# A change to a kernel

A Trainium2 kernel in raw Bass. Each change is traced through the code before it is run; then its result is given, and at the end why.

## The kernel

This version passes the check below. Parts that the changes do not touch are left out, as marked.

~~~python
from contextlib import ExitStack
import concourse.bass as bass
from concourse import mybir
ALU = mybir.AluOpType
ACT = mybir.ActivationFunctionType
AX = mybir.AxisListType
F32 = mybir.dt.float32
F32R = mybir.dt.float32r
I32 = mybir.dt.int32
P = 128
HEADS = 8
EPS = 1e-5
MASKED = -1000000.0
LOWEST = -3.0e38
RSQRT_MAGIC = 0x5F3759DF
NEWTON = 3
NEWTON_OPS = 4
def block(nc, x, cond, mask, ln_w, ln_b, Wq, bq, Wk, bk, Wv, bv, W_emb, b_emb, ln2_w, ln2_b, W_out, b_out, out):
    B, S, D = x.shape
    TE = cond.shape[1]
    T = S // P
    C = D // P
    DH = D // HEADS
    HC = P // DH
    KE = TE // P
    ME = 2 * D // P
# ... lines 27 to 30 left out
    with ExitStack() as ctx:
        def sb(name, shape, dt=F32):
            return ctx.enter_context(nc.sbuf_tensor(name, shape, dt))
        def sem(name):
            return ctx.enter_context(nc.semaphore(name))
        bank = [ctx.enter_context(nc.psum_tensor(f"bank{n}", [P, 512], F32)) for n in range(8)]
        K_BANKS = [0, 1]
        QV_BANKS = [2, 3, 4, 5]
        KT_BANKS = [0, 1]
        YT_BANKS = [6, 7]
        QT_BANKS = [2, 3]
        ATT_BANK = 0
        XT_BANKS = [4, 5]
        O_BANKS = [0, 1]
        Y_BANKS = [1, 2, 3, 6]
        LAST_O_BANKS = [2, 3, 4, 5]
        COLS_BANK, COND_T_BANK, BIAS_COL_BANK, BIAS_ROW_BANK = 0, 1, 7, 6
        EMB_BANK = 7
        ident = sb("ident", [P, P])
        head_block = sb("head_block", [P, HC, DH])
        ones = sb("ones", [P, P], F32R)
        wk_raw = sb("wk_raw", [P, C, D])
        wk_hi, wk_lo = sb("wk_hi", [P, C, D], F32R), sb("wk_lo", [P, C, D], F32R)
        wqv_raw = sb("wqv_raw", [P, C, 2 * D])
        wqv_hi, wqv_lo = sb("wqv_hi", [P, C, 2 * D], F32R), sb("wqv_lo", [P, C, 2 * D], F32R)
        wo_raw = sb("wo_raw", [P, C, D])
        wo_hi, wo_lo = sb("wo_hi", [P, C, D], F32R), sb("wo_lo", [P, C, D], F32R)
        vectors = [("ln_w", ln_w, C), ("ln_b", ln_b, C), ("bk", bk, C), ("ln2_w", ln2_w, C), ("ln2_b", ln2_b, C),
                   ("b_emb", b_emb, ME)]
        VR = sum(rows for _, _, rows in vectors)
        vec_rows, vec_cols = sb("vec_rows", [VR, P]), sb("vec_cols", [P, VR])
        col, at = {}, 0
        for name, _, rows in vectors:
            col[name] = vec_cols[:, at:at + rows]
            at += rows
        ln_w_col, ln_b_col, bk_in, ln2_w_col, ln2_b_col, b_emb_col = (
            col[name] for name in ("ln_w", "ln_b", "bk", "ln2_w", "ln2_b", "b_emb"))
        bk_col = sb("bk_col", [P, C])
        bqv_in = sb("bqv_in", [1, 2 * D])
        bqv_row = sb("bqv_row", [1, 2 * D])
        bqv_parts = sb("bqv_parts", [P, 2 * D], F32R)
        bo_all = sb("bo_all", [P, D])
        w_emb = sb("w_emb", [P, KE, 2 * D])
        cond_sb, cond_tanh, cond_silu2 = sb("cond_sb", [B, TE]), sb("cond_tanh", [B, TE]), sb("cond_silu2", [B, TE])
        cond_T = sb("cond_T", [P, KE, B])
        emb_T = sb("emb_T", [P, ME, B])
        half_gain, half_shift = sb("half_gain", [P, C, B]), sb("half_shift", [P, C, B])
        mod_scale, mod_shift = sb("mod_scale", [P, C, B]), sb("mod_shift", [P, C, B])
# ... lines 79 to 81 left out
        stats1, mv1, var1, rstd1, newt1 = (sb("stats1", [P, T, 6]), sb("mv1", [P, T, 2]), sb("var1", [P, T]),
                                           sb("rstd1", [P, T]), sb("newt1", [P, T]))
# ... lines 84 to 100 left out
        h_hi, h_lo = sb("h_hi", [P, C, S], F32R), sb("h_lo", [P, C, S], F32R)
        last_h_hi, last_h_lo = sb("last_h_hi", [P, C, S], F32R), sb("last_h_lo", [P, C, S], F32R)
        x_in, half_x_in, mask_in, stored = sem("x_in"), sem("half_x_in"), sem("mask_in"), sem("stored")
        cond_in, wk_in, wqv_in, wo_in, rows_in, bias_rows_in, emb_in, maskcol_in, bo_in = (
            sem("cond_in"), sem("wk_in"), sem("wqv_in"), sem("wo_in"), sem("rows_in"), sem("bias_rows_in"), sem("emb_in"),
            sem("maskcol_in"), sem("bo_in"))
        ident_zero, ident_ready, consts_ready = sem("ident_zero"), sem("ident_ready"), sem("consts_ready")
        cols_mm, cols_ready = sem("cols_mm"), sem("cols_ready")
        w_hi_ready, w_lo_ready, newton_step = sem("w_hi_ready"), sem("w_lo_ready"), sem("newton_step")
        bias_col_mm, bias_row_mm, bias_step, bias_ready = (
            sem("bias_col_mm"), sem("bias_row_mm"), sem("bias_step"), sem("bias_ready"))
        cond_tanh_ready, cond_silu_ready, cond_T_mm, cond_T_ready, emb_mm, emb_step, mod_ready = (
            sem("cond_tanh_ready"), sem("cond_silu_ready"), sem("cond_T_mm"), sem("cond_T_ready"), sem("emb_mm"),
            sem("emb_step"), sem("mod_ready"))
        xT_mm, k_mm, qv_mm, kT_mm, qT_mm, att_mm, y_mm, yT_mm, o_mm = (
            sem("xT_mm"), sem("k_mm"), sem("qv_mm"), sem("kT_mm"), sem("qT_mm"), sem("att_mm"), sem("y_mm"),
# ... lines 117 to 127 left out
        mask_ready, newton1_step, rstd1_ready, newton2_step, rstd2_ready, yhat_ready, h_lo_ready, x_biased = (
            sem("mask_ready"), sem("newton1_step"), sem("rstd1_ready"), sem("newton2_step"), sem("rstd2_ready"),
            sem("yhat_ready"), sem("h_lo_ready"), sem("x_biased"))
# ... lines 131 to 133 left out
        def await_then(eng, semaphore, value):
            eng.wait_ge(semaphore, value)
            eng.sem_inc(passed, 1)
        @program.sync
        def _(sp):
            def load_x(n):
                sp.dma_start(x_all[:, bass.ds(n, 1)].rearrange("p a t d -> p (a t d)"),
                             x_rows[bass.ds(n, 1)].rearrange("a p n -> (a p) n")).then_inc(x_in, 16)
            def load_mask(n):
                sp.dma_start(mask_raw[:], mask_rows[bass.ds(n, 1)].broadcast_to([P, S])).then_inc(mask_in, 16)
            def store(n):
                sp.wait_ge(out_ready, n * C + C)
                sp.dma_start(out_rows[bass.ds(n, 1)].rearrange("a p n -> (a p) n"),
                             x_all[:, bass.ds(n, 1)].rearrange("p a t d -> p (a t d)")).then_inc(stored, 16)
            half = T // 2
            for b, arrived in enumerate((half_x_in, x_in)):
                sp.dma_start(x_all[:, 0, b * half:(b + 1) * half, :].rearrange("p t d -> p (t d)"),
                             x_rows[0][:, b * half * D:(b + 1) * half * D]).then_inc(arrived, 16)
            row = 0
            for _, vector, rows in vectors:
                sp.dma_start(vec_rows[row:row + rows, :], vector.rearrange("(c p) -> c p", p=P)).then_inc(rows_in, 16)
                row += rows
            sp.dma_start(wk_raw[:], Wk.rearrange("(c p) n -> p c n", p=P)).then_inc(wk_in, 16)
            sp.dma_start(wqv_raw[:, :, 0:D], Wq.rearrange("(c p) n -> p c n", p=P)).then_inc(wqv_in, 16)
            sp.dma_start(wqv_raw[:, :, D:2 * D], Wv.rearrange("(c p) n -> p c n", p=P)).then_inc(wqv_in, 16)
            sp.dma_start(bqv_in[:, 0:D], bq.rearrange("(a d) -> a d", a=1)).then_inc(bias_rows_in, 16)
            sp.dma_start(bqv_in[:, D:2 * D], bv.rearrange("(a d) -> a d", a=1)).then_inc(bias_rows_in, 16)
            load_mask(0)
            sp.dma_start(mask_col[:], mask.rearrange("b (p t) o -> p b (t o)", t=T)).then_inc(maskcol_in, 16)
            sp.dma_start(bo_all[:], b_out.rearrange("(a d) -> a d", a=1).broadcast_to([P, D])).then_inc(bo_in, 16)
            sp.wait_ge(x_in, 16)
            load_x(1)
            sp.dma_start(w_emb[:], W_emb.rearrange("(k p) n -> p k n", p=P)).then_inc(emb_in, 16)
            sp.dma_start(wo_raw[:], W_out.rearrange("(c p) n -> p c n", p=P)).then_inc(wo_in, 16)
            sp.wait_ge(mask_ready, 1)
            load_mask(1)
            with sp.Fori(2, B) as n:
                sp.wait_ge(x_in, n * 16)
                load_x(n)
            sp.wait_ge(mask_ready, 2)
            load_mask(2)
            with sp.Fori(3, B) as n:
                sp.wait_ge(mask_ready, n)
                load_mask(n)
                store(n - 3)
            for n in range(B - 3, B - 1):
                store(n)
            for b in range(2):
                sp.wait_ge(out_ready, C * (B - 1) + b + 1)
                tiles = slice(b * T // 2, (b + 1) * T // 2)
                sp.dma_start(out_rows[B - 1][:, tiles.start * D:tiles.stop * D],
                             x_all[:, B - 1, tiles].rearrange("p t d -> p (t d)")).then_inc(stored, 16)
            sp.wait_ge(stored, 16 * (B + 1))
        @program.tensor
        def _(pe):
            def split_product(out_ap, stationary, moving, last=None, before=None):
                for c in range(C):
                    if before is not None:
                        before(c)
                    s_hi, s_lo = stationary(c)
                    m_hi, m_lo = moving(c)
                    nc.tensor.matmul(out_ap, lhsT=s_hi, rhs=m_hi, start=c == 0, stop=False)
                    nc.tensor.matmul(out_ap, lhsT=s_hi, rhs=m_lo, start=False, stop=False)
                    ins = nc.tensor.matmul(out_ap, lhsT=s_lo, rhs=m_hi, start=False, stop=c == C - 1 and last is None)
                if last is not None:
                    if before is not None:
                        before(C)
                    ins = nc.tensor.matmul(out_ap, lhsT=last[0], rhs=last[1], start=False, stop=True)
                return ins
            def tokens(t):
                return slice(t * P, (t + 1) * P)
            def channels(c):
                return slice(c * P, (c + 1) * P)
            def first_transpose_x():
                for t in range(T):
                    pe.wait_ge(xhat_ready, t + 1)
                    for c in range(C):
                        ins = nc.tensor.transpose(bank[XT_BANKS[c]][:, tokens(t)], xhat[:, t, channels(c)], ident[:])
                        if t == T - 1:
                            ins.then_inc(xT_mm, 1)
            def transpose_x(n):
                pe.wait_ge(xhat_ready, n * T + T)
                for c in range(C):
                    for t in range(T):
                        ins = nc.tensor.transpose(bank[XT_BANKS[c]][:, tokens(t)], xhat[:, t, channels(c)], ident[:])
                    ins.then_inc(xT_mm, 1)
            def project_k(n):
                pe.wait_ge(xT_lo_ready, n * C + C)
                for m in range(C):
                    if m == 1:
                        pe.wait_ge(y_ready, n * T - T + 1)
                    split_product(bank[K_BANKS[m]][:, :],
                                  lambda c: (wk_hi[:, c, channels(m)], wk_lo[:, c, channels(m)]),
                                  lambda c: (xT_hi[:, c, :], xT_lo[:, c, :])).then_inc(k_mm, 1)
            def first_project_k_hi():
                for m in range(C):
                    for c in range(C):
                        if m == 0:
                            pe.wait_ge(xT_hi_ready, c + 1)
                        for w in (wk_hi, wk_lo):
                            nc.tensor.matmul(bank[K_BANKS[m]][:, :], lhsT=w[:, c, channels(m)], rhs=xT_hi[:, c, :],
                                             start=c == 0 and w is wk_hi, stop=False)
            def first_project_k_lo():
                pe.wait_ge(xT_lo_ready, C)
                for m in range(C):
                    for c in range(C):
                        ins = nc.tensor.matmul(bank[K_BANKS[m]][:, :], lhsT=wk_hi[:, c, channels(m)],
                                               rhs=xT_lo[:, c, :], start=False, stop=c == C - 1)
                    ins.then_inc(k_mm, 1)
            def project_qv(n, t, first):
                def await_bias(c):
                    if c == C:
                        pe.wait_ge(bias_ready, 1)
                if not first and t < 2:
                    pe.wait_ge(y_ready, n * T - T + t + 2)
                split_product(bank[QV_BANKS[t]][:, :],
                              lambda c: (xT_hi[:, c, tokens(t)], xT_lo[:, c, tokens(t)]),
                              lambda c: (wqv_hi[:, c, :], wqv_lo[:, c, :]),
                              last=(ones[:], bqv_parts[:]), before=await_bias if first and t == 0 else None).then_inc(qv_mm, 1)
            def transpose_k(n, out):
                if out:
                    pe.wait_ge(out_ready, n * C - C)
                pe.wait_ge(k_exp_ready, n * C + C)
                for t in range(T):
# ... lines 258 to 260 left out
                    if t % 2 == 1:
                        ins.then_inc(kT_mm, 1)
            def transpose_y(n, first=False):
                if first:
                    pe.wait_ge(emb_step, 1)
                pe.wait_ge(yhat_ready, n * T + T)
                for c in range(C):
# ... lines 268 to 277 left out
            def attend_k_v(n):
# ... lines 279 to 285 left out
                ins.then_inc(att_mm, 1)
            def attend_q(n, first):
                pe.wait_ge(qT_ready, n * C + C)
                for t in range(T):
# ... lines 290 to 303 left out
            def project_out(n):
                pe.wait_ge(h_lo_ready, n * C + C)
                pe.wait_ge(k_masked, n * C + 3 * C)
                for b in range(2):
                    project_out_half(b)
# ... lines 309 to 329 left out
            def bias_columns():
                pe.wait_ge(wk_in, 16)
                for m in range(C):
                    for c in range(C):
                        ins = nc.tensor.matmul(bank[BIAS_COL_BANK][:, m:m + 1], lhsT=wk_raw[:, c, channels(m)],
                                               rhs=ln_b_col[:, c:c + 1], start=c == 0, stop=c == C - 1)
                ins.then_inc(bias_col_mm, 1)
            def bias_row():
                pe.wait_ge(wqv_in, 32)
                for c in range(C):
                    ins = nc.tensor.matmul(bank[BIAS_ROW_BANK][0:1, :], lhsT=ln_b_col[:, c:c + 1],
                                           rhs=wqv_raw[:, c, :], start=c == 0, stop=c == C - 1)
                ins.then_inc(bias_row_mm, 1)
            def transpose_cond():
                pe.wait_ge(cond_silu_ready, 1)
                for k in range(KE):
                    ins = nc.tensor.transpose(bank[COND_T_BANK][:, k * B:(k + 1) * B], cond_silu2[:, k * P:(k + 1) * P],
                                              ident[0:B, 0:B])
                ins.then_inc(cond_T_mm, 1)
            def embed(m):
                pe.wait_ge(emb_in, 16)
                for k in range(KE):
                    ins = nc.tensor.matmul(bank[EMB_BANK][:, m * B:(m + 1) * B], lhsT=w_emb[:, k, m * P:(m + 1) * P],
                                           rhs=cond_T[:, k, :], start=k == 0, stop=k == KE - 1)
                ins.then_inc(emb_mm, 1)
            def step(i, number=2, last=False):
                first, second = number == 0, number == 1
                for t in range(T):
                    if t == 2 and number >= 2:
                        project_out(i - 2)
                    project_qv(i, t, first)
                    if second:
                        embed(t)
                transpose_k(i, number >= 2)
                if not first:
                    transpose_y(i - 1, second)
                transpose_q(i)
                attend_k_v(i)
                if not last:
                    transpose_x(i + 1)
                attend_q(i, first)
                if not last:
                    project_k(i + 1)
            pe.wait_ge(ident_ready, 1)
            pe.wait_ge(rows_in, 16 * len(vectors))
            nc.tensor.transpose(bank[COLS_BANK][:, 0:VR], vec_rows[:], ident[0:VR, 0:VR]).then_inc(cols_mm, 1)
            pe.wait_ge(cols_ready, 1)
            transpose_cond()
            first_transpose_x()
            pe.wait_ge(w_lo_ready, 1)
            pe.wait_ge(cond_T_ready, 1)
            first_project_k_hi()
            bias_row()
            bias_columns()
            first_project_k_lo()
            pe.wait_ge(w_lo_ready, 2)
            step(0, number=0)
            step(1, number=1)
            with pe.Fori(2, B - 1) as i:
# ... lines 389 to 396 left out
        def _(dve):
            def average(n, stats, mv, step_sem):
                await_then(dve, step_sem, n * 4 + 1)
                for t in range(T):
                    ins = nc.vector.bn_aggr(mv[:, t, :], stats[:, t, :])
                ins.then_inc(step_sem, 1)
            def add_eps(n, mv, var, step_sem):
                dve.wait_ge(step_sem, n * 4 + 2)
                nc.vector.tensor_scalar(var[:], mv[:, :, 1], EPS, None, ALU.add).then_inc(step_sem, 1)
            def halve_bits(n, var, bits, step_sem):
                dve.wait_ge(step_sem, n * 4 + 3)
                nc.vector.tensor_scalar(bits[:], var[:].bitcast(I32), 1, None, ALU.logical_shift_right).then_inc(step_sem, 1)
            def guess(n, bits, rstd, step_sem, seed_sem):
                dve.wait_ge(step_sem, n * 4 + 4)
                nc.vector.tensor_scalar(rstd[:].bitcast(I32), bits[:], -1.0, float(RSQRT_MAGIC), ALU.mult,
                                        ALU.add).then_inc(seed_sem, 1)
            def newton_stages(count, var, rstd, work, ready):
                def square():
                    nc.vector.tensor_tensor(work[:], rstd[:], rstd[:], ALU.mult).then_inc(newton_step, 1)
                def half_product():
                    nc.vector.scalar_tensor_tensor(out=work[:], in0=work[:], scalar=-0.5, in1=var[:], op0=ALU.mult,
                                                   op1=ALU.mult).then_inc(newton_step, 1)
                def correct():
                    return nc.vector.scalar_tensor_tensor(out=rstd[:], in0=work[:], scalar=1.5, in1=rstd[:], op0=ALU.add,
                                                          op1=ALU.mult)
                def stage(s, at):
                    if at or s:
                        dve.wait_ge(newton_step, count + 3 * s + at)
                    (square, half_product)[at]()
                def corrected(s):
                    dve.wait_ge(newton_step, count + 3 * s + 2)
                    correct().then_inc(newton_step if s < NEWTON - 1 else ready, 1)
                return [stage_of for s in range(NEWTON) for stage_of in
                        (lambda s=s: stage(s, 0), lambda s=s: stage(s, 1), lambda s=s: corrected(s))]
            def x_statistics(n, halves=False):
                if halves:
                    dve.wait_ge(half_x_in, 16)
                else:
                    dve.wait_ge(x_in, n * 16 + 16)
                for t in range(T):
                    if halves and t == T // 2:
                        dve.wait_ge(x_in, 16)
                    ins = nc.vector.bn_stats(stats1[:, t, :], x_all[:, bass.ds(n, 1), t, :].rearrange("p a d -> p (a d)"))
                ins.then_inc(ln1_step, 1)
            def x_stages(n):
                return [lambda: average(n, stats1, mv1, ln1_step), lambda: add_eps(n, mv1, var1, ln1_step),
                        lambda: halve_bits(n, var1, bits1, ln1_step), lambda: guess(n, bits1, rstd1, ln1_step, seed1)]
            def y_stages(n):
                return [lambda: average(n, stats2, mv2, ln2_step), lambda: add_eps(n, mv2, var2, ln2_step),
                        lambda: halve_bits(n, var2, bits2, ln2_step), lambda: guess(n, bits2, rstd2, ln2_step, seed2)]
            def normalise_x(n):
                dve.wait_ge(rstd1_ready, n + 1)
                for t in range(T):
                    nc.vector.tensor_scalar(xhat[:, t, :], x_all[:, bass.ds(n, 1), t, :].rearrange("p a d -> p (a d)"),
                                            mv1[:, t, 0:1], rstd1[:, t:t + 1], ALU.subtract, ALU.mult).then_inc(xhat_ready, 1)
            def rest_of_xT(n):
                for c in range(C):
                    dve.wait_ge(xT_hi_ready, n * C + c + 1)
                    nc.vector.tensor_tensor(xT_lo[:, c, :], bank[XT_BANKS[c]][:, :], xT_hi[:, c, :].bitcast(F32),
                                            ALU.subtract).then_inc(xT_lo_ready, 1)
            def mask_k(n, c):
                dve.wait_ge(mask_ready, n + 1)
                await_then(dve, k_mm, n * C + c + 1)
                nc.vector.tensor_tensor_reduce(k_exp[:, c, :], bank[K_BANKS[c]][:, :],
                                               mask_add[:].rearrange("p t s -> p (t s)"), 1.0, LOWEST,
                                               ALU.add, ALU.max, k_max[:, c:c + 1]).then_inc(k_masked, 1)
            def shift_k(n):
                dve.wait_ge(k_masked, n * C + C)
                nc.vector.tensor_tensor(k_shift[:], k_max[:], bk_col[:], ALU.add).then_inc(k_step, 1)
            def bias_k(n):
                dve.wait_ge(k_step, n + 1)
                nc.vector.tensor_tensor(k_bias[:], bk_col[:], k_shift[:], ALU.subtract).then_inc(k_bias_ready, 1)
            def shift_q(n, t):
                q = bank[QV_BANKS[t]][:, 0:D].rearrange("p (h d) -> p h d", h=HEADS)
                dve.wait_ge(qv_mm, n * T + t + 1)
                nc.vector.tensor_reduce(q_max[:, t, :], q, AX.X, ALU.max).then_inc(q_max_ready, 1)
                dve.wait_ge(q_max_ready, n * T + t + 1)
                nc.vector.tensor_tensor(q_exp[:, t, :].rearrange("p (h d) -> p h d", h=HEADS), q,
                                        q_max[:, t, :].unsqueeze(2).to_broadcast([P, HEADS, DH]),
                                        ALU.subtract).then_inc(q_shifted, 1)
            def copy_k(n):
                dve.wait_ge(kT_mm, n * 2 + 1)
                nc.vector.tensor_copy(k_sb[:, 0:2, :].rearrange("p t d -> p (t d)"), bank[KT_BANKS[0]][:, :]).then_inc(k_low_ready, 1)
            def invert_k_sum(n):
                dve.wait_ge(k_exp_ready, n * C + C)
                nc.vector.reciprocal(k_rsum[:], k_sum[:]).then_inc(rsum_ready, 1)
# ... lines 483 to 489 left out
            def y_parts(t):
                return bank[Y_BANKS[t]][:, 0:C * (P + HC)].rearrange("p (c n) -> p c n", c=C)
            def invert_q_sums(n, t):
                dve.wait_ge(y_mm, n * T + t + 1)
                nc.vector.reciprocal(q_rsum[:, t, :].rearrange("p (c h) -> p c h", c=C),
                                     y_parts(t)[:, :, P:P + HC]).then_inc(y_rsum_ready, 1)
# ... lines 496 to 501 left out
            def y_statistics(n, t):
                dve.wait_ge(y_ready, n * T + t + 1)
                ins = nc.vector.bn_stats(stats2[:, t, :], y_sb[:, t, :])
                if t == T - 1:
                    ins.then_inc(ln2_step, 1)
            def normalise_y(n):
                invert_q_sums(n, 0)
                for t in range(T):
                    if t < T - 1:
                        invert_q_sums(n, t + 1)
                    divide_y(n, t)
# ... lines 513 to 521 left out
            def last_yhat(n):
                dve.wait_ge(rstd2_ready, n + 1)
                for t in range(T):
                    nc.vector.tensor_scalar(y_sb[:, t, :], y_sb[:, t, :], mv2[:, t, 0:1], rstd2[:, t:t + 1],
                                            ALU.subtract, ALU.mult).then_inc(yhat_ready, 1)
            def last_z(n, c):
                dve.wait_ge(yT_mm, n * C + c + 1)
                nc.vector.tensor_scalar(h_full[:, c, :], bank[YT_BANKS[c]][:, :], mod_scale[:, c, n:n + 1],
                                        mod_shift[:, c, n:n + 1], ALU.mult, ALU.add).then_inc(z_ready, 1)
            def last_rest_of_h(n, c):
                dve.wait_ge(h_hi_ready, n * C + c + 1)
                nc.vector.tensor_tensor(last_h_lo[:, c, :], h_full[:, c, :], last_h_hi[:, c, :].bitcast(F32),
                                        ALU.subtract).then_inc(last_h_lo_ready, 1)
            def last_add_out(n, t):
                dve.wait_ge(o_mm, n * 2 + t + 1)
                ins = nc.vector.tensor_tensor(x_all[:, n, t, :], bank[LAST_O_BANKS[t]][:, 0:D], x_all[:, n, t, :], ALU.add)
                if t % 2:
                    ins.then_inc(out_ready, 1)
            def copy_qT(n):
                for c in range(C):
                    dve.wait_ge(qT_mm, n * C + c + 1)
                    nc.vector.tensor_copy(qT[:, c, :], bank[QT_BANKS[c]][:, :]).then_inc(qT_ready, 1)
            def gate_h(n, c):
                dve.wait_ge(tanh_ready, n * C + c + 1)
                nc.vector.scalar_tensor_tensor(out=h_full[:, c, :], in0=h_tanh[:, c, :], scalar=1.0, in1=h_full[:, c, :],
                                               op0=ALU.add, op1=ALU.mult).then_inc(h_ready, 1)
            def add_out(n, b):
                dve.wait_ge(x_biased, n + 1)
                dve.wait_ge(o_mm, n * 2 + b + 1)
                rows = x_all[:, bass.ds(n, 1), 2 * b:2 * b + 2, :].rearrange("p a t d -> p (a t d)")
                nc.vector.tensor_tensor(rows, bank[O_BANKS[b]][:, :], rows, ALU.add).then_inc(out_ready, 1)
            def rest_of_scaled(lo, raw, hi, order):
                dve.wait_ge(w_hi_ready, order)
                for c in range(C):
                    ins = nc.vector.scalar_tensor_tensor(out=lo[:, c, :], in0=raw[:, c, :], scalar=ln_w_col[:, c:c + 1],
                                                         in1=hi[:, c, :].bitcast(F32), op0=ALU.mult, op1=ALU.subtract)
                ins.then_inc(w_lo_ready, 1)
            def rest_of_wo():
                dve.wait_ge(w_hi_ready, 3)
                nc.vector.tensor_tensor(wo_lo[:], wo_raw[:], wo_hi[:].bitcast(F32), ALU.subtract).then_inc(w_lo_ready, 1)
            def copy_cols():
                dve.wait_ge(cols_mm, 1)
                nc.vector.tensor_copy(vec_cols[:], bank[COLS_BANK][:, 0:VR]).then_inc(cols_ready, 1)
            def key_bias():
                dve.wait_ge(bias_col_mm, 1)
                nc.vector.tensor_tensor(bk_col[:], bank[BIAS_COL_BANK][:, 0:C], bk_in[:], ALU.add).then_inc(bias_ready, 1)
            def query_value_bias():
                dve.wait_ge(bias_row_mm, 1)
                dve.wait_ge(bias_rows_in, 32)
                dve.wait_ge(consts_ready, 1)
                nc.vector.tensor_tensor(bqv_row[:], bank[BIAS_ROW_BANK][0:1, :], bqv_in[:], ALU.add).then_inc(bias_step, 1)
                dve.wait_ge(bias_step, 1)
                nc.vector.tensor_copy(bqv_parts[0:1, :], bqv_row[:]).then_inc(bias_step, 1)
                dve.wait_ge(bias_step, 2)
                nc.vector.tensor_tensor(bqv_parts[32:33, :], bqv_row[:], bqv_parts[0:1, :].bitcast(F32),
                                        ALU.subtract).then_inc(bias_ready, 1)
            def silu_cond():
                dve.wait_ge(cond_tanh_ready, 1)
                nc.vector.scalar_tensor_tensor(out=cond_silu2[:], in0=cond_tanh[:], scalar=1.0, in1=cond_sb[:],
                                               op0=ALU.add, op1=ALU.mult).then_inc(cond_silu_ready, 1)
            def copy_cond_T():
                dve.wait_ge(cond_T_mm, 1)
                nc.vector.tensor_copy(cond_T[:].rearrange("p k b -> p (k b)"), bank[COND_T_BANK][:, 0:KE * B]).then_inc(cond_T_ready, 1)
            def modulation():
                dve.wait_ge(emb_mm, ME)
                for m in range(ME):
                    ins = nc.vector.tensor_scalar(emb_T[:, m, :], bank[EMB_BANK][:, m * B:(m + 1) * B], 0.5, b_emb_col[:, m:m + 1],
                                                  ALU.mult, ALU.add)
                ins.then_inc(emb_step, 1)
                dve.wait_ge(emb_step, 1)
                nc.vector.tensor_scalar(half_gain[:], emb_T[:, 0:C, :], 1.0, 0.5, ALU.add, ALU.mult)
                nc.vector.tensor_scalar(half_shift[:], emb_T[:, C:2 * C, :], 0.5, None, ALU.mult).then_inc(emb_step, 1)
                dve.wait_ge(emb_step, 2)
                for c in range(C):
                    nc.vector.tensor_scalar(mod_scale[:, c, :], half_gain[:, c, :], ln2_w_col[:, c:c + 1], None, ALU.mult)
                    ins = nc.vector.scalar_tensor_tensor(out=mod_shift[:, c, :], in0=half_gain[:, c, :], scalar=ln2_b_col[:, c:c + 1],
                                                         in1=half_shift[:, c, :], op0=ALU.mult, op1=ALU.add)
                ins.then_inc(mod_ready, 1)
            def step(i, number=2, stats=True):
                first, second = number == 0, number == 1
                x_stage, y_stage = x_stages(i + 2), y_stages(i)
                shift_q(i, 0)
                shift_q(i, 1)
                normalise_x(i + 1)
                if number >= 2:
                    add_out(i - 2, 0)
                    add_out(i - 2, 1)
                shift_q(i, 2)
                shift_q(i, 3)
                if second:
                    modulation()
                copy_k(i)
                invert_k_sum(i)
                if stats:
                    x_statistics(i + 2)
                    x_stage[0]()
                if not first:
                    gate_h(i - 1, 0)
                if stats:
                    x_stage[1]()
                normalise_att(i)
                if stats:
                    x_stage[2]()
                rest_of_xT(i + 1)
                if stats:
                    x_stage[3]()
                normalise_y(i)
                if not first:
                    gate_h(i - 1, 1)
                for t in range(T):
                    y_statistics(i, t)
                mask_k(i + 1, 0)
                y_stage[0]()
                mask_k(i + 1, 1)
                y_stage[1]()
                shift_k(i + 1)
                y_stage[2]()
                bias_k(i + 1)
                y_stage[3]()
# ... lines 641 to 671 left out
            x_statistics(0, halves=True)
            for stage in x_stages(0):
                stage()
            silu_cond()
            dve.wait_ge(seed1, 1)
            newton_x = newton_stages(0, var1, rstd1, newt1, rstd1_ready)
            for stage in newton_x[:3]:
                stage()
            copy_cols()
            for stage in newton_x[3:]:
                stage()
            copy_cond_T()
            normalise_x(0)
            rest_of_scaled(wk_lo, wk_raw, wk_hi, 1)
            rest_of_xT(0)
            rest_of_scaled(wqv_lo, wqv_raw, wqv_hi, 2)
            x_statistics(1)
            for stage in x_stages(1):
                stage()
            query_value_bias()
            key_bias()
            for c in range(C):
                mask_k(0, c)
            shift_k(0)
            bias_k(0)
# ... lines 697 to 704 left out
        def _(act):
            def split_hi_x(n):
                for c in range(C):
                    act.wait_ge(xT_mm, n * C + c + 1)
                    nc.scalar.activation(xT_hi[:, c, :], bank[XT_BANKS[c]][:, :], ACT.Copy).then_inc(xT_hi_ready, 1)
            def exp_k(n):
                act.wait_ge(k_bias_ready, n + 1)
                for c in range(C):
                    nc.scalar.activation(k_exp[:, c, :], k_exp[:, c, :], ACT.Exp, bias=k_bias[:, c:c + 1],
                                         accum_out=k_sum[:, c:c + 1]).then_inc(k_exp_ready, 1)
            def exp_q_and_mask_v(n, t):
                act.wait_ge(q_shifted, n * T + t + 1)
                nc.scalar.activation(q_exp[:, t, :], q_exp[:, t, :], ACT.Exp).then_inc(q_exp_ready, 1)
                nc.scalar.activation(v_sb[:, t, :], bank[QV_BANKS[t]][:, D:2 * D], ACT.Copy,
                                     scale=mask_col[:, bass.ds(n, 1), t:t + 1].rearrange("p a t -> p (a t)")).then_inc(v_ready, 1)
            def normalise_y(n):
                act.wait_ge(y_bias_ready, n + 1)
                for t in range(T):
                    nc.scalar.activation(y_sb[:, t, :], y_sb[:, t, :], ACT.Identity, scale=rstd2[:, t:t + 1],
                                         bias=y_bias[:, t:t + 1]).then_inc(yhat_ready, 1)
            def copy_k(n):
                act.wait_ge(kT_mm, n * 2 + 2)
                nc.scalar.activation(k_sb[:, 2:4, :].rearrange("p t d -> p (t d)"), bank[KT_BANKS[1]][:, :],
                                     ACT.Copy).then_inc(k_high_ready, 1)
            def copy_qT(n):
                for c in range(C):
                    act.wait_ge(qT_mm, n * C + c + 1)
                    nc.scalar.activation(qT[:, c, :], bank[QT_BANKS[c]][:, :], ACT.Copy).then_inc(qT_ready, 1)
            def modulate(n, c):
# ... lines 734 to 738 left out
            def split_hi_h(n, h_hi=h_hi):
                for c in range(C):
                    act.wait_ge(h_ready, n * C + c + 1)
                    nc.scalar.activation(h_hi[:, c, :], h_full[:, c, :], ACT.Copy).then_inc(h_hi_ready, 1)
            def step(i, first=False, second=False):
                exp_q_and_mask_v(i, 0)
                exp_q_and_mask_v(i, 1)
                if not first:
                    normalise_y(i - 1)
                exp_q_and_mask_v(i, 2)
                exp_q_and_mask_v(i, 3)
                copy_k(i)
                if second:
                    act.wait_ge(mod_ready, 1)
                if not first:
                    modulate(i - 1, 0)
                copy_qT(i)
                split_hi_x(i + 1)
                if not first:
                    modulate(i - 1, 1)
                    split_hi_h(i - 1)
                exp_k(i + 1)
            def last_step(i):
# ... lines 762 to 770 left out
                for c in range(C):
                    act.wait_ge(yT_mm, i * C + c + 1)
                    if c == 1:
                        act.wait_ge(z_ready, 1)
                    nc.scalar.activation(h_tanh[:, c, :], bank[YT_BANKS[c]][:, :], ACT.Tanh, scale=mod_scale[:, c, i:i + 1],
                                         bias=mod_shift[:, c, i:i + 1]).then_inc(tanh_ready, 1)
                split_hi_h(i, last_h_hi)
            act.dma_start(cond_sb[:], cond).then_inc(cond_in, 16)
            act.wait_ge(cond_in, 16)
            nc.scalar.activation(cond_tanh[:], cond_sb[:], ACT.Tanh, scale=0.5).then_inc(cond_tanh_ready, 1)
            act.wait_ge(cols_ready, 1)
            for arrived, raw, hi in ((16, wk_raw, wk_hi), (32, wqv_raw, wqv_hi)):
                act.wait_ge(wk_in if raw is wk_raw else wqv_in, arrived)
                for c in range(C):
                    ins = nc.scalar.activation(hi[:, c, :], raw[:, c, :], ACT.Copy, scale=ln_w_col[:, c:c + 1])
                ins.then_inc(w_hi_ready, 1)
            split_hi_x(0)
            act.wait_ge(wo_in, 16)
            nc.scalar.activation(wo_hi[:], wo_raw[:], ACT.Copy).then_inc(w_hi_ready, 1)
            act.wait_ge(maskcol_in, 16)
            exp_k(0)
            step(0, first=True)
# ... lines 793 to 797 left out
        def _(pool):
# ... lines 799 to 804 left out
            def newton(n, var, rstd, work, seed_sem, step_sem, ready_sem):
# ... lines 806 to 808 left out
                for s in range(NEWTON):
                    at = s * NEWTON_OPS
                    if s:
                        pool.wait_ge(step_sem, done * steps + at)
                    nc.gpsimd.tensor_tensor(work[:], rstd[:], rstd[:], ALU.mult).then_inc(step_sem, 1)
                    pool.wait_ge(step_sem, done * steps + at + 1)
                    nc.gpsimd.tensor_tensor(work[:], work[:], var[:], ALU.mult).then_inc(step_sem, 1)
                    await_then(pool, step_sem, done * steps + at + 2)
                    nc.gpsimd.tensor_scalar(work[:], work[:], -0.5, 1.5, ALU.mult, ALU.add).then_inc(step_sem, 1)
                    pool.wait_ge(step_sem, done * steps + at + 3)
                    ins = nc.gpsimd.tensor_tensor(rstd[:], rstd[:], work[:], ALU.mult)
                    ins.then_inc(step_sem if s < NEWTON - 1 else ready_sem, 1)
            def newton_x(n):
                newton(n, var1, rstd1, newt1, seed1, newton1_step, rstd1_ready)
            def newton_y(n):
# ... lines 824 to 828 left out
            def bias_x(n):
                pool.wait_ge(xhat_ready, n * T + T)
                rows = x_all[:, bass.ds(n, 1), :, :].rearrange("p a t d -> p (a t) d")
                nc.gpsimd.tensor_tensor(rows, rows, bo_all[:].unsqueeze(1).to_broadcast([P, T, D]), ALU.add).then_inc(x_biased, 1)
            def rest_of_h(n, h_hi=h_hi, h_lo=h_lo, chunks=C):
                for c in range(chunks):
                    pool.wait_ge(h_hi_ready, n * C + c + 1)
                    nc.gpsimd.tensor_tensor(h_lo[:, c, :], h_full[:, c, :], h_hi[:, c, :].bitcast(F32),
                                            ALU.subtract).then_inc(h_lo_ready, 1)
            def step(i, first=False, stats=True):
                prepare_mask(i + 1)
                bias_x(i + 1)
                if stats:
                    newton_x(i + 2)
                if not first:
                    rest_of_h(i - 1)
                newton_y(i)
# ... lines 846 to 869 left out
_INS = ["x", "cond_2048", "mask_BxSx1_fk1", "L0_cond_ln_w", "L0_cond_ln_b", "L0_cond_Wq", "L0_cond_bq", "L0_cond_Wk",
        "L0_cond_bk", "L0_cond_Wv", "L0_cond_bv", "L0_cond_W_emb", "L0_cond_b_emb", "L0_cond_ln2_w", "L0_cond_ln2_b",
        "L0_cond_W_out", "L0_cond_b_out"]
def kernel(**inputs):
# ... lines 874 to 878 left out
    for name in _INS:
        a = np.ascontiguousarray(inputs[name])
        arrays[f"in_{name}"] = a
        args.append(nc.dram_tensor(f"in_{name}", a.shape, mybir.dt.from_np(a.dtype), kind="ExternalInput").ap())
    shape = np.asarray(inputs["x"]).shape
    out = nc.dram_tensor("out", shape, F32, kind="ExternalOutput").ap()
# ... lines 885 to 888 left out
~~~

## The check

Each version is built for the chip and then run in the instruction-level simulator with its race detector on. The run must end, and the outputs must be finite and agree with the reference within bounds. A version can fail by a data race, a semaphore race, a deadlock, NaN or inf, wrong values, a read of memory that it has not written, or a refusal by the build. The simulator fills memory that was never written with NaN and refuses most reads of bytes that still belong to an earlier tile.

## Change 1, to the kernel above

~~~diff
--- before.py
+++ after.py
@@ -44,7 +44,7 @@
         O_BANKS = [0, 1]
         Y_BANKS = [1, 2, 3, 6]
         LAST_O_BANKS = [2, 3, 4, 5]
-        COLS_BANK, COND_T_BANK, BIAS_COL_BANK, BIAS_ROW_BANK = 0, 1, 7, 6
+        COLS_BANK, LATE_COLS_BANK, BIAS_COL_BANK, BIAS_ROW_BANK = 0, 3, 7, 6
         EMB_BANK = 7
         ident = sb("ident", [P, P])
         head_block = sb("head_block", [P, HC, DH])
@@ -55,16 +55,19 @@
         wqv_hi, wqv_lo = sb("wqv_hi", [P, C, 2 * D], F32R), sb("wqv_lo", [P, C, 2 * D], F32R)
         wo_raw = sb("wo_raw", [P, C, D])
         wo_hi, wo_lo = sb("wo_hi", [P, C, D], F32R), sb("wo_lo", [P, C, D], F32R)
-        vectors = [("ln_w", ln_w, C), ("ln_b", ln_b, C), ("bk", bk, C), ("ln2_w", ln2_w, C), ("ln2_b", ln2_b, C),
-                   ("b_emb", b_emb, ME)]
-        VR = sum(rows for _, _, rows in vectors)
-        vec_rows, vec_cols = sb("vec_rows", [VR, P]), sb("vec_cols", [P, VR])
-        col, at = {}, 0
-        for name, _, rows in vectors:
-            col[name] = vec_cols[:, at:at + rows]
-            at += rows
+        early_vectors = [("ln_w", ln_w, C), ("ln_b", ln_b, C), ("bk", bk, C)]
+        late_vectors = [("ln2_w", ln2_w, C), ("ln2_b", ln2_b, C), ("b_emb", b_emb, ME)]
+        EARLY, LATE = (sum(rows for _, _, rows in v) for v in (early_vectors, late_vectors))
+        early_rows, early_cols = sb("early_rows", [EARLY, P]), sb("early_cols", [P, EARLY])
+        late_rows, late_cols = sb("late_rows", [LATE, P]), sb("late_cols", [P, KE * B + LATE])
+        col = {}
+        for vectors, cols, at in ((early_vectors, early_cols, 0), (late_vectors, late_cols, KE * B)):
+            for name, _, rows in vectors:
+                col[name] = cols[:, at:at + rows]
+                at += rows
         ln_w_col, ln_b_col, bk_in, ln2_w_col, ln2_b_col, b_emb_col = (
             col[name] for name in ("ln_w", "ln_b", "bk", "ln2_w", "ln2_b", "b_emb"))
+        cond_T = late_cols[:, 0:KE * B].rearrange("p (k b) -> p k b", k=KE)
         bk_col = sb("bk_col", [P, C])
         bqv_in = sb("bqv_in", [1, 2 * D])
         bqv_row = sb("bqv_row", [1, 2 * D])
@@ -72,7 +75,6 @@
         bo_all = sb("bo_all", [P, D])
         w_emb = sb("w_emb", [P, KE, 2 * D])
         cond_sb, cond_tanh, cond_silu2 = sb("cond_sb", [B, TE]), sb("cond_tanh", [B, TE]), sb("cond_silu2", [B, TE])
-        cond_T = sb("cond_T", [P, KE, B])
         emb_T = sb("emb_T", [P, ME, B])
         half_gain, half_shift = sb("half_gain", [P, C, B]), sb("half_shift", [P, C, B])
         mod_scale, mod_shift = sb("mod_scale", [P, C, B]), sb("mod_shift", [P, C, B])
@@ -101,16 +103,16 @@
         h_hi, h_lo = sb("h_hi", [P, C, S], F32R), sb("h_lo", [P, C, S], F32R)
         last_h_hi, last_h_lo = sb("last_h_hi", [P, C, S], F32R), sb("last_h_lo", [P, C, S], F32R)
         x_in, half_x_in, mask_in, stored = sem("x_in"), sem("half_x_in"), sem("mask_in"), sem("stored")
-        cond_in, wk_in, wqv_in, wo_in, rows_in, bias_rows_in, emb_in, maskcol_in, bo_in = (
-            sem("cond_in"), sem("wk_in"), sem("wqv_in"), sem("wo_in"), sem("rows_in"), sem("bias_rows_in"), sem("emb_in"),
+        cond_in, wk_in, wqv_in, wo_in, early_in, late_in, bias_rows_in, emb_in, maskcol_in, bo_in = (
+            sem("cond_in"), sem("wk_in"), sem("wqv_in"), sem("wo_in"), sem("early_in"), sem("late_in"), sem("bias_rows_in"), sem("emb_in"),
             sem("maskcol_in"), sem("bo_in"))
         ident_zero, ident_ready, consts_ready = sem("ident_zero"), sem("ident_ready"), sem("consts_ready")
         cols_mm, cols_ready = sem("cols_mm"), sem("cols_ready")
         w_hi_ready, w_lo_ready, newton_step = sem("w_hi_ready"), sem("w_lo_ready"), sem("newton_step")
         bias_col_mm, bias_row_mm, bias_step, bias_ready = (
             sem("bias_col_mm"), sem("bias_row_mm"), sem("bias_step"), sem("bias_ready"))
-        cond_tanh_ready, cond_silu_ready, cond_T_mm, cond_T_ready, emb_mm, emb_step, mod_ready = (
-            sem("cond_tanh_ready"), sem("cond_silu_ready"), sem("cond_T_mm"), sem("cond_T_ready"), sem("emb_mm"),
+        cond_tanh_ready, cond_silu_ready, late_cols_mm, late_cols_ready, emb_mm, emb_step, mod_ready = (
+            sem("cond_tanh_ready"), sem("cond_silu_ready"), sem("late_cols_mm"), sem("late_cols_ready"), sem("emb_mm"),
             sem("emb_step"), sem("mod_ready"))
         xT_mm, k_mm, qv_mm, kT_mm, qT_mm, att_mm, y_mm, yT_mm, o_mm = (
             sem("xT_mm"), sem("k_mm"), sem("qv_mm"), sem("kT_mm"), sem("qT_mm"), sem("att_mm"), sem("y_mm"),
@@ -145,19 +147,23 @@
                 sp.wait_ge(out_ready, n * C + C)
                 sp.dma_start(out_rows[bass.ds(n, 1)].rearrange("a p n -> (a p) n"),
                              x_all[:, bass.ds(n, 1)].rearrange("p a t d -> p (a t d)")).then_inc(stored, 16)
+            def load_vectors(vectors, row_tile, arrived):
+                row = 0
+                for _, vector, rows in vectors:
+                    sp.dma_start(row_tile[row:row + rows, :], vector.rearrange("(c p) -> c p", p=P)).then_inc(arrived, 16)
+                    row += rows
             half = T // 2
             for b, arrived in enumerate((half_x_in, x_in)):
                 sp.dma_start(x_all[:, 0, b * half:(b + 1) * half, :].rearrange("p t d -> p (t d)"),
                              x_rows[0][:, b * half * D:(b + 1) * half * D]).then_inc(arrived, 16)
-            row = 0
-            for _, vector, rows in vectors:
-                sp.dma_start(vec_rows[row:row + rows, :], vector.rearrange("(c p) -> c p", p=P)).then_inc(rows_in, 16)
-                row += rows
+            load_vectors(early_vectors, early_rows, early_in)
             sp.dma_start(wk_raw[:], Wk.rearrange("(c p) n -> p c n", p=P)).then_inc(wk_in, 16)
             sp.dma_start(wqv_raw[:, :, 0:D], Wq.rearrange("(c p) n -> p c n", p=P)).then_inc(wqv_in, 16)
             sp.dma_start(wqv_raw[:, :, D:2 * D], Wv.rearrange("(c p) n -> p c n", p=P)).then_inc(wqv_in, 16)
             sp.dma_start(bqv_in[:, 0:D], bq.rearrange("(a d) -> a d", a=1)).then_inc(bias_rows_in, 16)
             sp.dma_start(bqv_in[:, D:2 * D], bv.rearrange("(a d) -> a d", a=1)).then_inc(bias_rows_in, 16)
+            sp.dma_start(cond_sb[:], cond).then_inc(cond_in, 16)
+            load_vectors(late_vectors, late_rows, late_in)
             load_mask(0)
             sp.dma_start(mask_col[:], mask.rearrange("b (p t) o -> p b (t o)", t=T)).then_inc(maskcol_in, 16)
             sp.dma_start(bo_all[:], b_out.rearrange("(a d) -> a d", a=1).broadcast_to([P, D])).then_inc(bo_in, 16)
@@ -335,17 +341,20 @@
                                                rhs=ln_b_col[:, c:c + 1], start=c == 0, stop=c == C - 1)
                 ins.then_inc(bias_col_mm, 1)
             def bias_row():
-                pe.wait_ge(wqv_in, 32)
-                for c in range(C):
-                    ins = nc.tensor.matmul(bank[BIAS_ROW_BANK][0:1, :], lhsT=ln_b_col[:, c:c + 1],
-                                           rhs=wqv_raw[:, c, :], start=c == 0, stop=c == C - 1)
+                for b in range(2):
+                    pe.wait_ge(wqv_in, 16 * b + 16)
+                    half = slice(b * D, (b + 1) * D)
+                    for c in range(C):
+                        ins = nc.tensor.matmul(bank[BIAS_ROW_BANK][0:1, half], lhsT=ln_b_col[:, c:c + 1],
+                                               rhs=wqv_raw[:, c, half], start=c == 0, stop=c == C - 1)
                 ins.then_inc(bias_row_mm, 1)
-            def transpose_cond():
+            def transpose_late():
                 pe.wait_ge(cond_silu_ready, 1)
+                pe.wait_ge(late_in, 16 * len(late_vectors))
                 for k in range(KE):
-                    ins = nc.tensor.transpose(bank[COND_T_BANK][:, k * B:(k + 1) * B], cond_silu2[:, k * P:(k + 1) * P],
-                                              ident[0:B, 0:B])
-                ins.then_inc(cond_T_mm, 1)
+                    nc.tensor.transpose(bank[LATE_COLS_BANK][:, k * B:(k + 1) * B], cond_silu2[:, k * P:(k + 1) * P], ident[0:B, 0:B])
+                nc.tensor.transpose(bank[LATE_COLS_BANK][:, KE * B:KE * B + LATE], late_rows[:],
+                                    ident[0:LATE, 0:LATE]).then_inc(late_cols_mm, 1)
             def embed(m):
                 pe.wait_ge(emb_in, 16)
                 for k in range(KE):
@@ -371,17 +380,17 @@
                 if not last:
                     project_k(i + 1)
             pe.wait_ge(ident_ready, 1)
-            pe.wait_ge(rows_in, 16 * len(vectors))
-            nc.tensor.transpose(bank[COLS_BANK][:, 0:VR], vec_rows[:], ident[0:VR, 0:VR]).then_inc(cols_mm, 1)
+            pe.wait_ge(early_in, 16 * len(early_vectors))
+            nc.tensor.transpose(bank[COLS_BANK][:, 0:EARLY], early_rows[:], ident[0:EARLY, 0:EARLY]).then_inc(cols_mm, 1)
             pe.wait_ge(cols_ready, 1)
-            transpose_cond()
+            bias_row()
             first_transpose_x()
             pe.wait_ge(w_lo_ready, 1)
-            pe.wait_ge(cond_T_ready, 1)
             first_project_k_hi()
-            bias_row()
             bias_columns()
+            transpose_late()
             first_project_k_lo()
+            pe.wait_ge(late_cols_ready, 1)
             pe.wait_ge(w_lo_ready, 2)
             step(0, number=0)
             step(1, number=1)
@@ -561,7 +570,7 @@
                 nc.vector.tensor_tensor(wo_lo[:], wo_raw[:], wo_hi[:].bitcast(F32), ALU.subtract).then_inc(w_lo_ready, 1)
             def copy_cols():
                 dve.wait_ge(cols_mm, 1)
-                nc.vector.tensor_copy(vec_cols[:], bank[COLS_BANK][:, 0:VR]).then_inc(cols_ready, 1)
+                nc.vector.tensor_copy(early_cols[:], bank[COLS_BANK][:, 0:EARLY]).then_inc(cols_ready, 1)
             def key_bias():
                 dve.wait_ge(bias_col_mm, 1)
                 nc.vector.tensor_tensor(bk_col[:], bank[BIAS_COL_BANK][:, 0:C], bk_in[:], ALU.add).then_inc(bias_ready, 1)
@@ -579,9 +588,9 @@
                 dve.wait_ge(cond_tanh_ready, 1)
                 nc.vector.scalar_tensor_tensor(out=cond_silu2[:], in0=cond_tanh[:], scalar=1.0, in1=cond_sb[:],
                                                op0=ALU.add, op1=ALU.mult).then_inc(cond_silu_ready, 1)
-            def copy_cond_T():
-                dve.wait_ge(cond_T_mm, 1)
-                nc.vector.tensor_copy(cond_T[:].rearrange("p k b -> p (k b)"), bank[COND_T_BANK][:, 0:KE * B]).then_inc(cond_T_ready, 1)
+            def copy_late_cols():
+                dve.wait_ge(late_cols_mm, 1)
+                nc.vector.tensor_copy(late_cols[:], bank[LATE_COLS_BANK][:, 0:KE * B + LATE]).then_inc(late_cols_ready, 1)
             def modulation():
                 dve.wait_ge(emb_mm, ME)
                 for m in range(ME):
@@ -672,24 +681,21 @@
             x_statistics(0, halves=True)
             for stage in x_stages(0):
                 stage()
-            silu_cond()
+            copy_cols()
             dve.wait_ge(seed1, 1)
-            newton_x = newton_stages(0, var1, rstd1, newt1, rstd1_ready)
-            for stage in newton_x[:3]:
+            for stage in newton_stages(0, var1, rstd1, newt1, rstd1_ready):
                 stage()
-            copy_cols()
-            for stage in newton_x[3:]:
-                stage()
-            copy_cond_T()
             normalise_x(0)
             rest_of_scaled(wk_lo, wk_raw, wk_hi, 1)
+            query_value_bias()
             rest_of_xT(0)
+            silu_cond()
             rest_of_scaled(wqv_lo, wqv_raw, wqv_hi, 2)
             x_statistics(1)
             for stage in x_stages(1):
                 stage()
-            query_value_bias()
             key_bias()
+            copy_late_cols()
             for c in range(C):
                 mask_k(0, c)
             shift_k(0)
@@ -775,15 +781,14 @@
                     nc.scalar.activation(h_tanh[:, c, :], bank[YT_BANKS[c]][:, :], ACT.Tanh, scale=mod_scale[:, c, i:i + 1],
                                          bias=mod_shift[:, c, i:i + 1]).then_inc(tanh_ready, 1)
                 split_hi_h(i, last_h_hi)
-            act.dma_start(cond_sb[:], cond).then_inc(cond_in, 16)
-            act.wait_ge(cond_in, 16)
-            nc.scalar.activation(cond_tanh[:], cond_sb[:], ACT.Tanh, scale=0.5).then_inc(cond_tanh_ready, 1)
             act.wait_ge(cols_ready, 1)
             for arrived, raw, hi in ((16, wk_raw, wk_hi), (32, wqv_raw, wqv_hi)):
                 act.wait_ge(wk_in if raw is wk_raw else wqv_in, arrived)
                 for c in range(C):
                     ins = nc.scalar.activation(hi[:, c, :], raw[:, c, :], ACT.Copy, scale=ln_w_col[:, c:c + 1])
                 ins.then_inc(w_hi_ready, 1)
+            act.wait_ge(cond_in, 16)
+            nc.scalar.activation(cond_tanh[:], cond_sb[:], ACT.Tanh, scale=0.5).then_inc(cond_tanh_ready, 1)
             split_hi_x(0)
             act.wait_ge(wo_in, 16)
             nc.scalar.activation(wo_hi[:], wo_raw[:], ACT.Copy).then_inc(w_hi_ready, 1)
~~~

### Trace

1. Hunks in the diff's order.
 - Bank constants: the bank 1 name for cond goes and `LATE_COLS_BANK` = 3 arrives.
 - `vec_rows`/`vec_cols` split into `early_rows`/`early_cols` and `late_rows`/`late_cols`. `cond_T` becomes a view of `late_cols[:, 0:KE * B]`.
 - Semaphores: `rows_in` becomes `early_in` and `late_in`. `cond_T_mm`/`cond_T_ready` become `late_cols_mm`/`late_cols_ready`.
 - SP: `load_vectors` issues the early group, then `cond_sb`, then the late group after the bias rows.
 - PE: `bias_row` works in two halves with waits `16 * b + 16` on `wqv_in`. `transpose_late` replaces `transpose_cond`. The prologue is reordered.
 - DVE: `copy_cols` and `copy_late_cols` take new shapes, and the prologue is reordered.
 - ACT: the cond DMA leaves this queue, and the tanh moves after the weight splits.

2. Shapes. `O_BANKS` takes two tiles of D in 512 columns, so D = 256, C = 2, T = 4, ME = 4. EARLY = 2+2+2 = 6 and LATE = 2+2+4 = 8. With `early_cols`, `ln_w` is at 0:2, `ln_b` at 2:4 and `bk` at 4:6. In `late_cols`, with `KE*B` as base, `ln2_w` is at +0, `ln2_b` at +2 and `b_emb` at +4:+8. The transposes write `[0:KE*B]` in B-wide pieces and then `[KE*B:KE*B+8]`, and one copy moves exactly that width. B is not printed, so the 512-column total cannot be formed. The SBUF total changes only by a small row tile.

3. Is each new transpose legal? `early_rows[:]` is [6, P] with `ident[0:6, 0:6]`, and `late_rows[:]` is [8, P] with `ident[0:8, 0:8]`. Both write fp32 to PSUM from partition 0. The transposes in bank 3 never accumulate, so a later start does not spoil earlier columns. This closes.

4. Does bank 0 stay ordered? `copy_cols` reads bank 0 and increments `cols_ready`. PE has `pe.wait_ge(cols_ready, 1)` before `first_project_k_hi` writes banks 0 and 1. It closes there. Bank 1 no longer holds cond, so dropping `cond_T_ready` from before that projection loses nothing.

5. Does bank 3 stay ordered? `transpose_late` writes it, and DVE reads it after `late_cols_mm` = 1. Its next PE writer is `project_qv(0, 1)` in `step(0)`, behind `pe.wait_ge(late_cols_ready, 1)`. Closed.

6. Readers of the column tiles.
 - ACT reads `ln_w_col` after `cols_ready`. DVE `rest_of_scaled` reads it after `w_hi_ready` 1, which ACT raises after that wait. `ln_b_col` is read on PE after `cols_ready`.
 - `key_bias` reads `bk_in` after `bias_col_mm`, which PE raises after `cols_ready`.
 - `embed` reads `cond_T` after PE's `late_cols_ready`. `modulation` reads the late columns after `emb_mm` = 4, from the same PE chain.
 - `cond_sb` is read by ACT after `cond_in` 16 and by DVE after `cond_tanh_ready`. All of these are written before being read.

7. Can the new order deadlock?
 - PE: early transpose, `cols_ready`, `bias_row`, x transposes, `w_lo_ready` 1, k hi, bias columns, `cond_silu_ready`, `late_in` 48, k lo, `late_cols_ready`, `w_lo_ready` 2.
 - DVE: statistics, `copy_cols`, Newton, `normalise_x(0)`, `w_hi_ready` 1, `bias_row_mm`, `xT_hi_ready` 1 and 2, `cond_tanh_ready`, `w_hi_ready` 2, `x_in` 32, `bias_col_mm`, `late_cols_mm`, then `k_mm`.
 - ACT: `cols_ready`, both weight splits, `cond_in`, tanh, `xT_mm`.
 - `bias_row` needs only `cols_ready` and DMAs. The tanh needs only a DMA. `silu_cond` follows `rest_of_xT(0)`, which needs the x transposes that PE issues before waiting on silu. `key_bias` needs `bias_columns`, which precedes `transpose_late`, and `transpose_late` precedes PE's wait on `late_cols_ready`. SP's `wait_ge(x_in, 16)` concerns a DMA already issued. There is no cycle.

8. `bias_ready` and `newton_step`. `query_value_bias` still increments `bias_ready` before `key_bias`, both on DVE, so `bias_ready` 1 still means the row. `newton_step` is incremented by the same stages in the same order; `copy_cols` between them touched another semaphore. `bias_step` keeps 1, 2. No count changed. Bank 6 is read by `query_value_bias`, and PE waits `bias_ready` 1 in `project_qv(0, 0)` before later uses.

9. Do the two halves in bank 6 damage each other? The group for columns 0:256 runs c = 0 with start and c = 1 with stop. Then columns 256:512 start anew. The Trainium skill's PSUM page states that `first_mm` clears the bits of the whole bank and not the data; the first group is already finished, so its sums remain. Values are right if the operands are.

10. The wait in `bias_row`. For b = 0: `pe.wait_ge(wqv_in, 16)` and then reads of `wqv_raw[:, c, 0:256]`. For b = 1 the wait is 32. The increments are from SP: `wqv_raw[:, :, 0:D]` from Wq `.then_inc(wqv_in, 16)`, and directly behind it `wqv_raw[:, :, D:2 * D]` from Wv `.then_inc(wqv_in, 16)`. No wait stands between the two issues, so both are in flight on one semaphore. Does 16 mean that Wq landed? Each DMA contributes sixteen +1 steps as its engines finish. The skill's DMA page says that when two DMAs in flight share a semaphore, early engine completions of the later one can fill the count. For example, 12 engines of Wq and 4 of Wv give 16 while 4 engines' share of Wq is missing. The same SP queue does not give FIFO completion.

11. Does another wait cover it? PE's earlier waits are `ident_ready`, `early_in` 48 and `cols_ready`. `cols_ready` comes from DVE after `cols_mm`, with x-loading waits. None involves Wq. ACT waits `wqv_in` at 32 and is not upstream of this point. Before the change, PE waited only for 32, the total of both, which was unambiguous. So the wait at 16 is open.

12. Comparison with other shared DMA semaphores. `early_in` is awaited at 48 for three DMAs, `late_in` at 48 for three, and `bias_rows_in` at 32 for two: all full totals. `x_in` has each next load issued after `wait_ge(x_in, n * 16)`, and the first x halves use two different semaphores. Only `wqv_in` at 16 is a partial wait over concurrent increments.

13. Weighing. Addresses, banks, columns and the cross-engine chain hold. The one fault is the wait for 16 on `wqv_in`, which either of two unordered DMAs can help to meet. Its consequence is also an unordered read of the Wq half of `wqv_raw`, but the root is the ambiguous semaphore value, met at the wait before the read. The forecast is a semaphore race, with a data race on `wqv_raw` as the next likeliest report.

Verdict before the run: it fails with a semaphore race (chance of passing: 8 in 100).

### Result

The version failed with a semaphore race.

~~~text
SemaphoreRace: PE (I-145) waits for semaphore $106 wqv_in >= 16, which can be met by SP (I-58) (incremented it to 16) and also by SP (I-59) (incremented it to 32): on hardware the wait may pass after either.
~~~

## Trying a fix

Step 10 found it: PE (I-145) is the first-half wait in `bias_row`, and SP's I-58 and I-59 are the Wq and Wv loads that both count on `wqv_in`. The repair gives each load its own semaphore, so the half-by-half start stays.

~~~diff
--- before.py
+++ after.py
@@ -104,6 +104,6 @@
         last_h_hi, last_h_lo = sb("last_h_hi", [P, C, S], F32R), sb("last_h_lo", [P, C, S], F32R)
         x_in, half_x_in, mask_in, stored = sem("x_in"), sem("half_x_in"), sem("mask_in"), sem("stored")
-        cond_in, wk_in, wqv_in, wo_in, early_in, late_in, bias_rows_in, emb_in, maskcol_in, bo_in = (
-            sem("cond_in"), sem("wk_in"), sem("wqv_in"), sem("wo_in"), sem("early_in"), sem("late_in"), sem("bias_rows_in"), sem("emb_in"),
+        cond_in, wk_in, wq_in, wv_in, wo_in, early_in, late_in, bias_rows_in, emb_in, maskcol_in, bo_in = (
+            sem("cond_in"), sem("wk_in"), sem("wq_in"), sem("wv_in"), sem("wo_in"), sem("early_in"), sem("late_in"), sem("bias_rows_in"), sem("emb_in"),
             sem("maskcol_in"), sem("bo_in"))
         ident_zero, ident_ready, consts_ready = sem("ident_zero"), sem("ident_ready"), sem("consts_ready")
@@ -159,6 +159,6 @@
             load_vectors(early_vectors, early_rows, early_in)
             sp.dma_start(wk_raw[:], Wk.rearrange("(c p) n -> p c n", p=P)).then_inc(wk_in, 16)
-            sp.dma_start(wqv_raw[:, :, 0:D], Wq.rearrange("(c p) n -> p c n", p=P)).then_inc(wqv_in, 16)
-            sp.dma_start(wqv_raw[:, :, D:2 * D], Wv.rearrange("(c p) n -> p c n", p=P)).then_inc(wqv_in, 16)
+            sp.dma_start(wqv_raw[:, :, 0:D], Wq.rearrange("(c p) n -> p c n", p=P)).then_inc(wq_in, 16)
+            sp.dma_start(wqv_raw[:, :, D:2 * D], Wv.rearrange("(c p) n -> p c n", p=P)).then_inc(wv_in, 16)
             sp.dma_start(bqv_in[:, 0:D], bq.rearrange("(a d) -> a d", a=1)).then_inc(bias_rows_in, 16)
             sp.dma_start(bqv_in[:, D:2 * D], bv.rearrange("(a d) -> a d", a=1)).then_inc(bias_rows_in, 16)
@@ -342,6 +342,6 @@
                 ins.then_inc(bias_col_mm, 1)
             def bias_row():
-                for b in range(2):
-                    pe.wait_ge(wqv_in, 16 * b + 16)
+                for b, arrived in enumerate((wq_in, wv_in)):
+                    pe.wait_ge(arrived, 16)
                     half = slice(b * D, (b + 1) * D)
                     for c in range(C):
@@ -783,6 +783,7 @@
                 split_hi_h(i, last_h_hi)
             act.wait_ge(cols_ready, 1)
-            for arrived, raw, hi in ((16, wk_raw, wk_hi), (32, wqv_raw, wqv_hi)):
-                act.wait_ge(wk_in if raw is wk_raw else wqv_in, arrived)
+            for arrivals, raw, hi in (((wk_in,), wk_raw, wk_hi), ((wq_in, wv_in), wqv_raw, wqv_hi)):
+                for arrived in arrivals:
+                    act.wait_ge(arrived, 16)
                 for c in range(C):
                     ins = nc.scalar.activation(hi[:, c, :], raw[:, c, :], ACT.Copy, scale=ln_w_col[:, c:c + 1])
~~~

Each wait for 16 now has one DMA that can meet it, and PE reads only the half which that DMA wrote. ACT waits for both before it reads `wqv_raw`, and DVE follows through `w_hi_ready` 2. One semaphore is added. The remaining risks are a left-out use of `wqv_in` and a fault in the reordered prologue that the first stop hid; the printed waits show neither, so a pass is likely. Chance of passing: 88 in 100.

The patched version passed the check.

The patched version passed, so each wait for 16 is now accepted as naming one load; it was not run on a chip. The patch cures the fault. The half-by-half `bias_row` stays, and ACT still waits for both loads as before, so no overlap is given up; the price is one more semaphore. The pass also rules out a left-out use of `wqv_in` that would stop the build. The printed code shows no other place to mend.

## Why change 1 failed

The deciding rule is in the Trainium skill's DMA page: two DMAs in flight on one semaphore can fill each other's count, and issue on one queue does not order completion. Before the change, PE waited only for 32 on `wqv_in`, the full total of both loads, which no mixture of partial completions can reach early.

That page reports stale reads on trn2 from this pattern, so a chip can be harmed: `bias_row` could multiply a part of Wq that has not landed. Harm for this kernel itself is not run.

The trace in hindsight. The real cause was reached by steps 10 to 12, and the result settles the doubt left open at the end of step 11. The data race in step 13 is the same fault seen from the read. Step 2 could not form the bank 3 width, since B is not printed; the failing version was built and its run reached this race, so the build did not refuse that width. The failing run could not test the deadlock argument of step 7, because the race was reported first; the patched version keeps that order of work and ran to its end, which bears the argument out.

To carry over. When a change splits a wait for the full total of several DMAs into partial waits, check whether those DMAs share a semaphore and are in flight together; if so, a partial count identifies none of them.
